# A change to a kernel

A Trainium2 kernel in Tile for eight cores. Each change is traced through the code before it is run; then its result is given, and at the end why.

## The inputs

From the reference program:

~~~python
kernel_name = 'mk_seq_postln_d1_jaxref_r8_0f6d5a'
~~~

The reference program's inputs, by name, type and shape, before any split over the cores:

~~~text
L0_attn_x: bfloat16 [2, 1024, 512]
L0_attn_Wq: bfloat16 [512, 512]
L0_attn_Wk: bfloat16 [512, 128]
L0_attn_Wv: bfloat16 [512, 128]
L0_attn_Wo: bfloat16 [512, 512]
L0_ffn_gate_w: bfloat16 [16, 512]
L0_ffn_w_gate_up: bfloat16 [16, 256, 512]
L0_ffn_w_down: bfloat16 [16, 512, 128]
L0_ffn_shared_w_gate_up: bfloat16 [1024, 512]
L0_ffn_shared_w_down: bfloat16 [512, 512]
~~~

## The kernel

This version passes the check below.

~~~python
import numpy as np
import ml_dtypes
from contextlib import ExitStack
import concourse.bass as bass
from concourse import mybir
AX = mybir.AxisListType.X
BF = mybir.dt.bfloat16
F16 = mybir.dt.float16
F32 = mybir.dt.float32
E = mybir.EngineType
ACTF = mybir.ActivationFunctionType
ALU = mybir.AluOpType
PSUM = bass.MemoryType.PSUM
ALL = ("core_a", "core_b", "hbm")
GROUPS = [list(range(8))]
S = 1024
D = 512
EPS = 1e-5
QK_SCALE = 0.125
EXP_SCALE = 0.25 / QK_SCALE**2
MAX_SCORE = 80.0
def input_shard_spec():
    return {
        "L0_attn_x": ("core_a", None, None),
        "L0_ffn_w_gate_up": (ALL, None, None),
        "L0_ffn_w_down": (ALL, None, None),
        "L0_ffn_shared_w_gate_up": (ALL, None),
        "L0_ffn_shared_w_down": (ALL, None),
    }
def _tables():
    inv = 1.0 / 10000.0 ** (np.arange(0, 16, 2, dtype=np.float64) / 16)
    ang = np.arange(S, dtype=np.float64)[None, :] * inv[:, None]
    cos, sin = np.cos(ang), np.sin(ang)
    tab = np.zeros((32, S), np.float64)
    for d in range(16):
        tab[d] = cos[d // 2]
        tab[16 + d] = sin[d // 2] * (1.0 if d % 2 == 0 else -1.0)
    tab = (np.tile(tab, (4, 1)) * QK_SCALE).astype(np.float16)
    p = np.arange(128)[:, None]
    i = np.arange(32)[None, :]
    per = []
    for c in range(4):
        mask = np.where(p <= 4 * i + c, 0.0, -1e30).astype(ml_dtypes.bfloat16).view(np.float16)
        per.append(np.concatenate([tab[:, 256 * c : 256 * c + 256], tab[:, c::4], mask], 1))
    ident = np.eye(128)
    perm = np.zeros((128, 128))
    for j in range(4):
        for d in range(16):
            perm[32 * j + d, 32 * j + d] = 1
            perm[32 * j + 16 + (d ^ 1), 32 * j + d] = 1
            perm[32 * j + (d ^ 1), 32 * j + 16 + d] = 1
            perm[32 * j + 16 + d, 32 * j + 16 + d] = 1
    groups = np.repeat(np.eye(4), 32, 0)
    cst = np.concatenate([ident, perm, groups], 1).astype(ml_dtypes.bfloat16)
    return np.ascontiguousarray(np.stack(per)), cst
def kernel(tc, ins, outs):
    nc = tc.nc
    x, Wq, Wk, Wv, Wo = (ins["L0_attn_" + n] for n in ("x", "Wq", "Wk", "Wv", "Wo"))
    gate_w, wgu, wd, sgu, sd = (
        ins["L0_ffn_" + n] for n in ("gate_w", "w_gate_up", "w_down", "shared_w_gate_up", "shared_w_down")
    )
    out = outs[0]
    per, cst = _tables()
    per_d = nc.inline_tensor(per, name="per_c")
    cst_d = nc.inline_tensor(cst, name="cst_c")
    pid = nc.partition_id()
    c = pid % 4
    ab = pid // 4
    with ExitStack() as st:
        const = st.enter_context(tc.tile_pool(name="const", bufs=1))
        att = st.enter_context(tc.tile_pool(name="att", bufs=1))
        early = st.enter_context(tc.tile_pool(name="early", bufs=1))
        first_cm = tc.tile_pool(name="first", bufs=1, reuse_waits="tile")
        first = first_cm.__enter__()
        misc = st.enter_context(tc.tile_pool(name="misc", bufs=2, space=PSUM))
        ybank = st.enter_context(tc.tile_pool(name="ybank", bufs=1, space=PSUM))
        start_cm = tc.tile_pool(name="start", bufs=5, space=PSUM, reuse_waits="tile")
        startp = start_cm.__enter__()
        st.enter_context(tc.manual_schedule(engines={E.PE, E.Pool, E.DVE, E.Activation}))
        def mt(shape, dt=F32):
            return misc.tile(shape, dt, tag="m", name="m")
        def ps_tile(shape, dt=F32):
            return startp.tile(shape, dt, tag="p", name="p")
        kg = [const.tile([128, 8, 256], F16, name=f"kg{G}") for G in range(2)]
        vg = const.tile([128, 8, 256], F16, name="vg")
        gs = const.tile([128, 8, 768], BF, name="gs")
        ge = [const.tile([128, 8, 1536], BF, name=f"ge{e}") for e in range(2)]
        every = [const.tile([128, 8, D], BF, name="ev0")] + [
            const.tile([128, 8, D // 2], BF, name=f"ev{h}") for h in (1, 2)
        ]
        shared = [kg[0], vg, kg[1], gs, *ge, *every]
        cc = st.enter_context(
            tc.collective(replica_groups=GROUPS, shared_outs=[t[:] for t in shared], sems=9)
        )
        def allgather(n, src):
            dst = shared[n]
            inc = cc.remote_dma_broadcast_einops(
                dst[:], src, remote_sem=cc.sems[n], repeat="R p f -> S p R f"
            )
            cc.wait_inc(cc.sems[n], inc, acquire=[dst[:]])
        cs = const.tile([128, 260], BF, name="cs")
        nc.scalar.dma_start(out=cs[:], in_=cst_d[:, :])
        ident, perm, groups = cs[:, 0:128], cs[:, 128:256], cs[:, 256:260]
        wk = first.tile([128, 4, 128], BF, name="wk")
        xk = first.tile([128, 2, D], BF, name="xk")
        nc.sync.dma_start(
            out=xk[:], in_=x[0, :, :].rearrange("(c b p) h -> c p b h", c=4, p=128)[bass.ds(c, 1)].squeeze(0)
        )
        nc.sync.dma_start(out=wk[:], in_=Wk[:, :].rearrange("(k p) n -> p k n", p=128))
        wv = first.tile([128, 4, 128], BF, name="wv")
        nc.sync.dma_start(out=wv[:], in_=Wv[:, :].rearrange("(k p) n -> p k n", p=128))
        pc = const.tile([128, 544], F16, name="pc")
        nc.sync.dma_start(out=pc[:], in_=per_d[:, :, :][bass.ds(c, 1)].squeeze(0))
        tk, tq, mk = pc[:, 0:256], pc[:, 256:512], pc[:, 512:544].bitcast(BF)
        wq = [first.tile([128, 4, 256], BF, name=f"wq{G}") for G in range(2)]
        def load_wq(G):
            nc.sync.dma_start(
                out=wq[G][:], in_=Wq[:, 256 * G : 256 * G + 256].rearrange("(k p) n -> p k n", p=128)
            )
        load_wq(0)
        xo = const.tile([128, 2, D], BF, name="xo")
        nc.sync.dma_start(
            out=xo[:], in_=x[0, :, :].rearrange("(t p c) h -> c p t h", c=4, p=128)[bass.ds(c, 1)].squeeze(0)
        )
        load_wq(1)
        sgu_n = early.tile([128, D], BF, name="sgu_n")
        nc.sync.dma_start(out=sgu_n[:], in_=sgu[:, :])
        sd_n = early.tile([64, D], BF, name="sd_n")
        nc.sync.dma_start(out=sd_n[:], in_=sd[:, :])
        zz = const.tile([128, 512], BF, name="zz")
        nc.vector.memset(zz[:], 0.0)
        pw = const.tile([128, 1], F32, name="pw")
        nc.gpsimd.memset(pw[:], -0.5)
        vaug = const.tile([128, 8, 8, 32], F16, name="vaug")
        nc.gpsimd.memset(vaug[:, :, :, 16:17], 1.0)
        KT = [att.tile([128, 4, S], F16, name=f"KT{G}") for G in range(2)]
        QT = [att.tile([128, 4, 256], F16, name=f"QT{G}") for G in range(2)]
        ptz = {off: att.tile([128, 16, 128], BF, name=f"ptz{off}") for off in (32, 64, 96)}
        for G, eng in ((0, nc.vector), (1, nc.gpsimd)):
            eng.memset(KT[G][:].rearrange("p j k -> p (j k)").bitcast(F32), 0.0)
        for off in ptz:
            nc.gpsimd.memset(ptz[off][:, :, 0:off], 0.0)
        def spin(n, alloc=ps_tile, w=256):
            ps = alloc([128, 512])
            for _ in range(n):
                nc.tensor.matmul(ps[:, 0:w], zz[:, 0:128], zz[:, 0:w], start=True, stop=True)
        spin(8, w=512)
        wkd = first.tile([128, 32, 2, 16], BF, name="wkd")
        wqd = first.tile([128, 32, 2, 16, 4], BF, name="wqd")
        wkd_v = wkd[:].rearrange("p (k G j) s d -> p k G (j s d)", k=4, G=2)
        wqd_v = wqd[:].rearrange("p (k G j) s d e -> p k G e (j s d)", k=4, G=2)
        for s_, eng in ((0, nc.vector.tensor_copy), (1, nc.scalar.copy)):
            eng(wkd[:, :, s_, :], wk[:].rearrange("p k (g d) -> p (k g) d", d=16))
        wqd_g = wqd[:].rearrange("p (k G j) s d e -> p G s k j d e", k=4, G=2)
        wq_g = [w[:].rearrange("p k (j e d) -> p k j d e", j=4, e=4) for w in wq]
        def dup_q(eng, G, s_, ks=range(4)):
            for k in ks:
                eng(wqd_g[:, G, s_, k], wq_g[G][:, k])
        def xposes(dst, src, engs):
            for b, eng in enumerate(engs):
                ps = ps_tile([128, 4, 128], BF)
                for k in range(4):
                    nc.tensor.transpose(ps[:, k, :], src[:, b, 128 * k : 128 * k + 128], ident)
                eng(dst[:, :, 128 * b : 128 * b + 128], ps[:])
        xkT = first.tile([128, 4, 256], BF, name="xkT")
        xposes(xkT, xk, [nc.vector.tensor_copy] * 2)
        spin(3)
        kab = first.tile([128, 2, 256], F16, name="kab")
        km = [first.tile([128, 256], F16, name=f"km{G}") for G in range(2)]
        vm = first.tile([128, 256], F16, name="vm")
        dup_q(nc.scalar.copy, 0, 1)
        def own_keys(G):
            ps = ps_tile([128, 256])
            for k in range(4):
                nc.tensor.matmul(ps[:], wkd_v[:, k, G], xkT[:, k, :], start=k == 0, stop=k == 3)
            nc.vector.tensor_mul(kab[:, G], ps[:], tk)
        def pair(G, eng):
            ps = ps_tile([128, 256])
            nc.tensor.matmul(ps[:], perm, kab[:, G], start=True, stop=True)
            eng(km[G][:], ps[:])
        own_keys(0)
        spin(4)
        dup_q(nc.vector.tensor_copy, 0, 0, (0,))
        pair(0, nc.vector.tensor_copy)
        own_keys(1)
        dup_q(nc.vector.tensor_copy, 0, 0, (1, 2, 3))
        xoT = first.tile([128, 4, 256], BF, name="xoT")
        xposes(xoT, xo, (nc.vector.tensor_copy, nc.scalar.copy))
        psv = ps_tile([128, 2, 128])
        for b in range(2):
            for k in range(4):
                nc.tensor.matmul(
                    psv[:, b, :], xkT[:, k, 128 * b : 128 * b + 128], wv[:, k, :], start=k == 0, stop=k == 3
                )
        nc.scalar.copy(vm[:], psv[:].rearrange("p b n -> p (b n)"))
        pair(1, nc.scalar.copy)
        allgather(0, km[0][:])
        allgather(1, vm[:])
        allgather(2, km[1][:])
        gu_n = early.tile([128, 4, D], BF, name="gu_n")
        nc.scalar.dma_start(out=gu_n[:], in_=wgu[:, :, :].rearrange("e (b p) h -> p (e b) h", p=128))
        wd_n = early.tile([128, 8, 128], BF, name="wd_n")
        nc.scalar.dma_start(out=wd_n[:], in_=wd[:, :, :].rearrange("e (b p) i -> p (e b) i", p=128))
        gw_n = early.tile([16, D], BF, name="gw_n")
        nc.scalar.dma_start(out=gw_n[:], in_=gate_w[:, :])
        wo = const.tile([128, 4, D], BF, name="wo")
        nc.scalar.dma_start(out=wo[:], in_=Wo[:, :].rearrange("(k p) n -> p k n", p=128))
        def keys(G, eng, js):
            src = kg[G][:].rearrange("p (a r) f -> p a r f", a=2)
            for j in js:
                rows = slice(32 * j, 32 * j + 32)
                eng(
                    KT[G][rows, j, :].rearrange("p (r t) -> p r t", r=4),
                    src[rows, bass.ds(ab, 1)].squeeze(1),
                )
        def queries(G, alloc):
            w = 1 if G == 0 else 2
            for e in range(4):
                if e % w == 0:
                    ps = alloc([128, w, 256])
                for k in range(4):
                    nc.tensor.matmul(ps[:, e % w, :], wqd_v[:, k, G, e], xoT[:, k, :], start=k == 0, stop=k == 3)
                if e % w == 0 and w == 2:
                    yield
                    continue
                nc.vector.tensor_mul(
                    QT[G][:, e + 1 - w : e + 1, :], ps[:], tq.unsqueeze(1).to_broadcast([128, w, 256])
                )
                yield
        q0 = queries(0, ps_tile)
        next(q0)
        next(q0)
        keys(0, nc.vector.tensor_copy, (0, 1))
        keys(0, nc.gpsimd.tensor_copy, (3,))
        keys(0, nc.scalar.copy, (2,))
        dup_q(nc.scalar.copy, 1, 1)
        for _ in q0:
            pass
        dup_q(nc.vector.tensor_copy, 1, 0)
        vgb = vg[:].rearrange("p (a r) f -> p a r f", a=2)[:, bass.ds(ab, 1)].squeeze(1)
        vgb = vgb.rearrange("p r (b g d) -> p (r b) g d", b=2, g=8)
        nc.vector.tensor_copy(vaug[:, :, :, 0:16], vgb)
        idf = const.tile([128, 128], F32, name="idf")
        nc.gpsimd.tensor_copy(idf[:], ident)
        ident16 = const.tile([128, 128], F16, name="ident16")
        nc.gpsimd.tensor_copy(ident16[:], ident)
        me = [early.tile([128, 1536], BF, name=f"me{e}") for e in range(2)]
        gT = const.tile([128, 4, 16], F32, name="gT")
        def expert_chunks():
            ms = early.tile([128, 768], BF, name="ms")
            ps = mt([128, 768], BF)
            for k in range(4):
                nc.tensor.transpose(ps[:, 128 * k : 128 * k + 128], sgu_n[:, 128 * k : 128 * k + 128], ident)
            for s in range(4):
                nc.tensor.transpose(
                    ps[:, 512 + 64 * s : 576 + 64 * s], sd_n[:, 128 * s : 128 * s + 128], ident[0:64, 0:64]
                )
            nc.vector.tensor_copy(ms[:], ps[:])
            allgather(3, ms[:])
            yield
            for e in range(2):
                ps = mt([128, 4, 2, 128], BF)
                for k in range(4):
                    for b in range(2):
                        nc.tensor.transpose(ps[:, k, b, :], gu_n[:, 2 * e + b, 128 * k : 128 * k + 128], ident)
                    if k == 1:
                        yield
                nc.vector.tensor_copy(me[e][:, 0:1024], ps[:].rearrange("p k b i -> p (k b i)"))
                yield
                ps = mt([128, 512], BF)
                for b in range(4):
                    nc.tensor.transpose(ps[:, 128 * b : 128 * b + 128], wd_n[:, 4 * e + b, :], ident)
                nc.vector.tensor_copy(me[e][:, 1024:1536], ps[:])
                allgather(4 + e, me[e][:])
                yield
            ps = mt([128, 4, 16], BF)
            for k in range(4):
                nc.tensor.transpose(ps[:, k, :], gw_n[:, 128 * k : 128 * k + 128], ident[0:16, 0:16])
            nc.vector.tensor_copy(gT[:], ps[:])
            yield
        sgu_g = gs[:, :, 0:512].rearrange("p r (k i) -> p r k i", k=4)
        sd_g = gs[:, :, 512:768].rearrange("p r (s h) -> p s r h", s=4)
        gu_g = [g[:, :, 0:1024].rearrange("p r (k i) -> p r k i", k=4) for g in ge]
        wd_g = [g[:, :, 1024:1536] for g in ge]
        start_cm.__exit__(None, None, None)
        def units(half):
            if half == 0:
                return [(half, G, kbs) for G in range(2) for kbs in ((0,), (1,), (2, 3))]
            return [(half, G, kbs) for G in range(2) for kbs in ((0,), (1,), (2,), (3,), (4,), (5,), (6, 7))]
        on = [att.tile([128, 2, 16, 16], F16, name=f"on{h}") for h in range(2)]
        class Attn:
            def __init__(self, spool, pvpool):
                self.spool, self.pvpool = spool, pvpool
                self.pts = {}
            @staticmethod
            def geom(u):
                half, G, kbs = u
                pos = 0
                for kb in kbs:
                    off = max(0, 32 * kb - 128 * half)
                    yield kb, off, 128 - off, 32 * kb >= 128 * half, pos
                    pos += 4 * (128 - off)
            def scores(self, u, jp):
                half, G, kbs = u
                sp = self.spool.tile([128, 2, 512], F32, name="sp")
                def cols(a, pos, n):
                    return sp[:, a, pos : pos + 4 * n].rearrange("p (e n) -> p e n", e=4)
                blocks = list(self.geom(u))
                for a in range(2):
                    todo = [(kb, off, n, diag, pos, m) for m in (0, 1) for kb, off, n, diag, pos in blocks if diag or not m]
                    for x_, (kb, off, n, diag, pos, m) in enumerate(todo):
                        flags = dict(start=x_ == 0, stop=x_ == len(todo) - 1)
                        if m:
                            nc.tensor.matmul(
                                cols(a, pos, n)[:, :, 0:32], ident, mk.unsqueeze(1).to_broadcast([128, 4, 32]), **flags
                            )
                        else:
                            nc.tensor.matmul(
                                cols(a, pos, n),
                                KT[G][:, 2 * jp + a, 128 * kb : 128 * kb + 128],
                                QT[G][:, :, 128 * half + off : 128 * half + 128],
                                **flags,
                            )
                for kb, off, n, diag, pos in self.geom(u):
                    w = pos + 4 * n
                    if jp == 0:
                        self.pts[u, kb] = ptz[off] if off else att.tile([128, 16, 128], BF, name="pt", tag="pt", bufs=3)
                    nc.scalar.activation(
                        self.pts[u, kb][:, 8 * jp : 8 * jp + 8, off:128].rearrange("p (a e) n -> p a e n", a=2),
                        sp[:, :, pos:w].rearrange("p a (e n) -> p a e n", e=4),
                        ACTF.Exp,
                        scale=EXP_SCALE,
                    )
            def values(self, u):
                half, G, kbs = u
                if kbs[0] == 0:
                    self.pv = self.pvpool.tile([128, 16, 32], F32, name="pv")
                last = kbs[-1] == (3 if half == 0 else 7)
                for kb, off, n, diag, pos in self.geom(u):
                    pt = self.pts[u, kb]
                    for j in range(4):
                        for e in range(4):
                            nc.tensor.matmul(
                                self.pv[:, 4 * j + e, 0:17],
                                pt[:, 4 * j + e, :],
                                vaug[:, kb, 4 * G + j, 0:17],
                                start=kb == 0 and j == 0 and e == 0,
                                stop=last and kb == kbs[-1] and j == 3 and e == 3,
                            )
                if last:
                    rs = att.tile([128, 16], F32, name="rs", bufs=2)
                    nc.vector.reciprocal(rs[:], self.pv[:, :, 16])
                    nc.vector.tensor_mul(
                        on[half][:, G], self.pv[:, :, 0:16], rs[:].unsqueeze(2).to_broadcast([128, 16, 16])
                    )
        def layernorm(dst, src, lo=0, hi=None):
            stt = work.tile([128, 6], F32, name="stt")
            nc.vector.bn_stats(stt[:], src)
            mv = work.tile([128, 2], F32, name="mv")
            nc.vector.bn_aggr(mv[:], stt[:])
            rstd = work.tile([128, 1], F32, name="rstd")
            nc.gpsimd.tensor_scalar_add(rstd[:], mv[:, 1:2], EPS)
            nc.gpsimd.tensor_tensor(rstd[:], rstd[:], pw[:], ALU.pow)
            def apply():
                for d, s in zip(dst, [src] if len(dst) == 1 else [src[:, 0:256], src[:, 256:512]]):
                    nc.vector.tensor_scalar(d, s, mv[:, 0:1], rstd[:], ALU.subtract, ALU.mult)
            return apply
        class Post:
            def __init__(self, half, alloc):
                self.half, self.alloc = half, alloc
            def flip(self):
                of = on[self.half][:].rearrange("p G h d -> p (G h d)")
                ps = self.alloc([128, 4, 128], F16)
                idh = ident16[:]
                for k in range(4):
                    nc.tensor.transpose(ps[:, k, :], of[:, 128 * k : 128 * k + 128], idh)
                oT = work.tile([128, 4, 128], F16, name="oT")
                (nc.scalar.copy if self.half else nc.vector.tensor_copy)(oT[:], ps[:])
                self.oT = oT
            def proj(self):
                ps = self.alloc([128, 512], F32)
                for k in range(4):
                    nc.tensor.matmul(ps[:], self.oT[:, k, :], wo[:, k, :], start=k == 0, stop=k == 3)
                r = work.tile([128, 512], F32, name="r", tag="r")
                nc.vector.tensor_add(r[:], ps[:], xo[:, self.half, :])
                self.x1 = work.tile([128, 512], F32, name="x1")
                self.ln = layernorm([self.x1[:]], r[:])
            def xT(self):
                ps = self.alloc([128, 4, 128], F32)
                for k in range(4):
                    nc.tensor.transpose(ps[:, k, :], self.x1[:, 128 * k : 128 * k + 128], idf[:])
                self.x1T = work.tile([128, 4, 128], F16, name="x1T")
                x1Tf = self.x1Tf = work.tile([128, 4, 128], F32, name="x1Tf", bufs=1)
                if self.half:
                    nc.scalar.copy(self.x1T[:], ps[:])
                    nc.vector.tensor_copy(x1Tf[:], ps[:])
                else:
                    nc.vector.tensor_copy(x1Tf[:], ps[:])
                    nc.vector.tensor_copy(self.x1T[:], x1Tf[:])
            def route(self):
                lg = self.alloc([128, 16], F32)
                for k in range(4):
                    nc.tensor.matmul(lg[:], self.x1Tf[:, k, :], gT[:, k, :], start=k == 0, stop=k == 3)
                l = work.tile([128, 16], F32, name="l")
                nc.vector.tensor_copy(l[:], lg[:])
                m8 = work.tile([128, 8], F32, name="m8")
                nc.vector.max(m8[:], l[:])
                nm = work.tile([128, 1], F32, name="nm")
                nc.vector.tensor_scalar_mul(nm[:], m8[:, 0:1], -1.0)
                p = work.tile([128, 16], F32, name="p")
                nc.scalar.activation(p[:], l[:], ACTF.Exp, bias=nm[:])
                self.rt = l, m8, p
            def route2(self):
                l, m8, p = self.rt
                pm = work.tile([128, 16], F32, name="pm")
                den = work.tile([128, 1], F32, name="den")
                nc.vector.scalar_tensor_tensor(
                    pm[:], l[:], m8[:, 1:2], p[:], ALU.is_ge, ALU.mult, accum_out=den[:]
                )
                rd = work.tile([128, 1], F32, name="rd")
                nc.vector.reciprocal(rd[:], den[:])
                self.cb = work.tile([128, 16], BF, name="cb")
                nc.vector.tensor_scalar(self.cb[:], pm[:], rd[:], 0.5, ALU.mult, ALU.mult)
            def cT(self):
                ps = self.alloc([16, 128], BF)
                nc.tensor.transpose(ps[:], self.cb[:], ident)
                self.cbT = work.tile([16, 128], BF, name="cbT")
                nc.vector.tensor_copy(self.cbT[:], ps[:])
                self.cw = work.tile([128, 2, 8, 128], BF, name="cw")
            def cwb(self, q):
                ps = self.alloc([128, 4, 128], F32)
                for i in range(4):
                    e = 2 * (4 * (q % 2) + i) + q // 2
                    nc.tensor.matmul(ps[:, i, :], ident[0:16, e : e + 1].to_broadcast([16, 128]), self.cbT[:], start=True, stop=True)
                (nc.scalar.copy if self.half else nc.vector.tensor_copy)(self.cw[:, q // 2, 4 * (q % 2) : 4 * (q % 2) + 4, :], ps[:])
        class Ffn:
            def __init__(self, post, gpool, ypool):
                self.post, self.gpool, self.ypool = post, gpool, ypool
                self.gu = []
                self.deep = False
            def gate_up(self, batch, which, q):
                if q == 0:
                    self.gu = self.gu[:which] + [self.gpool()]
                dst = self.gu[which]
                for k in range(4):
                    if batch == 0:
                        lw = sgu_g[:, 4 * which + q, k, :]
                    else:
                        lw = gu_g[(batch - 1) // 2][:, 4 * ((batch - 1) % 2) + q, k, 128 * which : 128 * which + 128]
                    nc.tensor.matmul(
                        dst[:, 128 * q : 128 * q + 128], lw, self.post.x1T[:, k, :], start=k == 0, stop=k == 3
                    )
                if which == 1 and q == 1:
                    self.s2 = work.tile([128, 512], BF, name="s2")
                    nc.vector.scalar_tensor_tensor(self.s2[:], self.th[:], 1.0, self.gu[0], ALU.add, ALU.mult)
                    if batch:
                        b = batch - 1
                        cwv = self.post.cw[:, b // 2, 4 * (b % 2) : 4 * (b % 2) + 4, :]
                        s3 = work.tile([128, 512], BF, name="s3")
                        nc.vector.tensor_mul(s3[:], self.s2[:], cwv.rearrange("p e t -> p (e t)"))
                        self.s2 = s3
                if q < 3:
                    return
                if which == 0:
                    th = work.tile([128, 512], BF, name="th")
                    nc.scalar.activation(th[:], dst, ACTF.Tanh, scale=0.5)
                    self.th = th
                    return
                a = work.tile([128, 4, 128], BF, name="a")
                af = a[:].rearrange("p e t -> p (e t)")
                if batch == 0:
                    nc.vector.scalar_tensor_tensor(af, self.s2[:], 0.5, dst, ALU.mult, ALU.mult)
                else:
                    for h in (0, 1) if batch == 4 and self.post.half else (slice(0, 512),):
                        h = slice(256 * h, 256 * h + 256) if isinstance(h, int) else h
                        nc.vector.tensor_mul(af[:, h], self.s2[:, h], dst[:, h])
                self.a = a
            def down(self, batch, q, a):
                if batch == 0:
                    if q == 0:
                        self.y = self.ypool()
                    rhs = sd_g[:, q]
                else:
                    b = batch - 1
                    rhs = wd_g[b // 2][:, 4 * (b % 2) + q, :]
                nc.tensor.matmul(
                    self.y, a[:, q, :], rhs, start=batch == 0 and q == 0, stop=batch == 4 and q == 3
                )
            def chunks(self):
                prev = None
                for batch in range(6):
                    g = [("g", batch, 0, q) for q in range(4)] if batch < 5 else []
                    u = [("g", batch, 1, q) for q in range(4)] if batch < 5 else []
                    pa = prev
                    dn = [("d", batch - 1, q, pa) for q in range(4)] if pa is not None else []
                    ch = g + u + dn if self.deep else g + dn + u
                    for i, t in enumerate(ch):
                        if t[0] == "g":
                            self.gate_up(*t[1:])
                        else:
                            self.down(*t[1:])
                        yield
                    prev = self.a
            def finish(self, pieces):
                r2 = work.tile([128, 512], F32, name="r2", tag="r")
                nc.vector.tensor_add(r2[:], self.y, self.post.x1[:])
                fin = work.tile([128, 512], BF, name="fin")
                w = 512 // len(pieces)
                parts = [fin[:, w * i : w * i + w] for i in range(len(pieces))]
                layernorm(parts, r2[:])()
                half = self.post.half
                for i, (n, part) in enumerate(zip(pieces, parts)):
                    allgather(n, part)
                for i, n in enumerate(pieces):
                    for b in range(2):
                        nc.sync.dma_start(
                            out=out[b, 512 * half : 512 * half + 512, w * i : w * i + w].rearrange(
                                "(p c) h -> p c h", c=4
                            ),
                            in_=shared[n][:, 4 * b : 4 * b + 4, :],
                        )
        def take(gen, n):
            for _ in range(n):
                if next(gen, "end") == "end":
                    return False
            return True
        def yalloc(shape, dt=F32):
            return ybank.tile(shape, dt, tag="y", name="y")
        post = [Post(0, mt), Post(1, None)]
        def ytile():
            return ybank.tile([128, 512], F32, tag="y", name="y")[:]
        fA = Ffn(post[0], lambda: mt([128, 512])[:], ytile)
        pa = post[0]
        def ffn_a():
            pa.alloc = yalloc
            fA.deep = True
            yield from fA.chunks()
        seq = units(0) + units(1)
        n_a = len(units(0))
        ex = expert_chunks()
        fill = ffn_a()
        sq = [att.tile([128, 2, S], BF, name=f"sq{G}") for G in range(2)]
        flag = att.tile([1, 1], mybir.dt.int32, name="flag")
        mwide = att.tile([128, 224], BF, name="mwide")
        def squares(G):
            q = QT[G][:].rearrange("p e q -> p (e q)")
            nc.vector.tensor_mul(sq[G][:, 0], q, q)
            k = kg[G][:].rearrange("p (a r) f -> p a r f", a=2)[:, bass.ds(ab, 1)].squeeze(1)
            nc.vector.tensor_mul(sq[G][:, 1].rearrange("p (r t) -> p r t", r=4), k, k)
        def norms():
            ps = mt([128, 2, 16, 4])
            for i in range(32):
                X, G, ch = i // 16, i // 8 % 2, i % 8
                nc.tensor.matmul(
                    ps[:, X, i % 16, :], sq[G][:, X, 128 * ch : 128 * ch + 128], groups, start=i == 0, stop=i == 31
                )
            mx = att.tile([128, 2], F32, name="mx")
            nc.vector.reduce_max(mx[:], ps[:].rearrange("p x c j -> p x (c j)"), axis=AX)
            return mx
        def bound(mx):
            ps = mt([1, 2, 128])
            for X in range(2):
                nc.tensor.matmul(ps[:, X, :], mx[:, X : X + 1], idf[:], start=X == 0, stop=X == 1)
            m2 = att.tile([1, 2], F32, name="m2")
            nc.vector.reduce_max(m2[:], ps[:], axis=AX)
            pr = att.tile([1, 1], F32, name="pr")
            nc.vector.tensor_mul(pr[:], m2[:, 0:1], m2[:, 1:2])
            nc.vector.tensor_single_scalar(flag[:], pr[:], (MAX_SCORE / EXP_SCALE) ** 2, ALU.is_le)
        step = tc.alloc_semaphore("step")
        xs = att.tile([128, 6], F32, name="xs")
        def exact_attention(half, alloc):
            nkb = 4 if half == 0 else 8
            banks = [alloc([128, 512]), alloc([128, 512])]
            pt = sq[0][:].rearrange("p x (k q) -> p (x k) q", q=128).bitcast(F16)
            ptT = sq[1][:].rearrange("p x (k q) -> p (x k) q", q=128).bitcast(F16)
            pn = pt.rearrange("p k q -> p (k q)")
            nb = nkb // 4
            V, A, P = nc.vector, nc.scalar, nc.tensor
            per_head = 6 + 4 * nb
            heads = [(G, h) for G in range(2) for h in range(16)]
            def at_step(eng, n, *insts):
                eng.wait_ge(step, n)
                for i in insts:
                    last = i()
                last.then_inc(step, 1)
            def scores(G, e, j):
                for g in range(nb):
                    diag = [kb for kb in range(4 * g, 4 * g + 4) if 32 * kb >= 128 * half]
                    last = P.matmul(
                        banks[g][:],
                        QT[G][:, bass.ds(e, 1), 128 * half : 128 * half + 128].squeeze(1),
                        KT[G][:, bass.ds(j, 1), 512 * g : 512 * g + 512].squeeze(1),
                        start=True,
                        stop=not diag,
                    )
                    for kb in diag:
                        off = 32 * kb - 128 * half
                        last = P.matmul(
                            banks[g][:, 128 * (kb % 4) : 128 * (kb % 4) + 128],
                            mwide[:, 96 - off : 224 - off],
                            ident,
                            start=False,
                            stop=kb == diag[-1],
                        )
                return last
            def turned(g):
                return banks[g][:, 0:256].bitcast(F16).rearrange("p (b q) -> p b q", b=4)
            def flips(g):
                for b in range(4):
                    last = P.transpose(turned(g)[:, b, :], pt[:, 4 * g + b, :], ident16[:])
                return last
            def mix(G, j):
                for kb in range(nkb):
                    last = P.matmul(
                        banks[0][:, 0:17],
                        ptT[:, kb, :],
                        vaug[:, kb, bass.ds(4 * G + j, 1), 0:17].squeeze(1),
                        start=kb == 0,
                        stop=kb == nkb - 1,
                    )
                return last
            with tc.tile_critical(name=f"exact{half}", sync_engine=E.DVE):
                at_step(V, 0, lambda: V.memset(mwide[:, 0:96], -1e30))
                at_step(V, 1, lambda: V.tensor_copy(mwide[:, 96:128], mk))
                at_step(V, 2, lambda: V.memset(mwide[:, 128:224], 0.0))
                at_step(V, 3, lambda: V.memset(xs[:], -1e30))
                for n, (G, h) in enumerate(heads):
                    t = 5 + per_head * n
                    for g in range(nb):
                        at_step(V, t + g, lambda: V.reduce_max(xs[:, g : g + 1], banks[g][:], axis=AX))
                    t += nb
                    at_step(V, t, lambda: V.tensor_max(xs[:, 2:3], xs[:, 0:1], xs[:, 1:2]))
                    at_step(V, t + 1, lambda: V.tensor_scalar_mul(xs[:, 3:4], xs[:, 2:3], -EXP_SCALE))
                    t += 2
                    for g in range(nb):
                        at_step(
                            A,
                            t + g,
                            lambda: A.activation(
                                pn[:, 512 * g : 512 * g + 512],
                                banks[g][:],
                                ACTF.Exp,
                                scale=EXP_SCALE,
                                bias=xs[:, 3:4],
                            ),
                        )
                    t += nb
                    for g in range(nb):
                        at_step(V, t + 2 * g + 1, lambda: V.tensor_copy(ptT[:, 4 * g : 4 * g + 4, :], turned(g)))
                    t += 2 * nb + 1
                    at_step(V, t, lambda: V.reciprocal(xs[:, 4:5], banks[0][:, 16:17]))
                    at_step(
                        V,
                        t + 1,
                        lambda: V.tensor_scalar_mul(on[half][:, G, h, :], banks[0][:, 0:16], xs[:, 4:5]),
                    )
                V.wait_ge(step, 4 + per_head * len(heads))
                V.sem_clear(step)
                for G in range(2):
                    with nc.Fori(0, 16, engines=[E.PE]) as h:
                        t = 4 + per_head * (h + 16 * G)
                        at_step(P, t, lambda: scores(G, h % 4, h // 4))
                        for g in range(nb):
                            at_step(P, t + 3 + 2 * nb + 2 * g, lambda: flips(g))
                        at_step(P, t + 3 + 4 * nb, lambda: mix(G, h // 4))
        with tc.tile_pool(name="spool", bufs=2, space=PSUM, reuse_waits="tile") as spool, tc.tile_pool(
            name="pvpool", bufs=1, space=PSUM, reuse_waits="tile"
        ) as pvpool:
            at = Attn(spool, pvpool)
            at.scores(seq[0], 0)
            at.scores(seq[0], 1)
            q1 = queries(1, mt)
            take(q1, 2)
            at.scores(seq[1], 0)
            keys(1, nc.gpsimd.tensor_copy, range(4))
            side = [pa.route, pa.route2, pa.cT] + [lambda q=q: pa.cwb(q) for q in range(4)]
            for i, u in enumerate(seq):
                if i + 1 < len(seq):
                    at.scores(seq[i + 1], 1)
                at.values(u)
                if i + 2 < len(seq):
                    at.scores(seq[i + 2], 0)
                if i == 0:
                    take(q1, 3)
                    first_cm.__exit__(None, None, None)
                    work = st.enter_context(tc.tile_pool(name="work", bufs=2, reuse_waits="tile"))
                    squares(0)
                elif i <= 5:
                    take(ex, (1, 2, 1, 0, 1)[i - 1])
                    if i == 1:
                        squares(1)
                    elif i == 3:
                        mx = norms()
                    elif i == 4:
                        bound(mx)
                    elif i == 5:
                        safe = nc.values_load(flag[:], engines=[E.PE, E.Activation, E.DVE], min_val=0, max_val=1)
                elif i == 6:
                    take(ex, 1)
                    with tc.If(safe == 0):
                        exact_attention(0, mt)
                    pa.flip()
                elif i == 7:
                    take(ex, 1)
                    pa.proj()
                elif i == 8:
                    take(ex, 2)
                elif i == 9:
                    pa.ln()
                    pa.xT()
                else:
                    if i > 10 and side:
                        side.pop(0)()
                    take(fill, 2)
        with tc.tile_pool(name="xpool", bufs=5, space=PSUM, reuse_waits="tile") as xpool:
            def xt(shape, dt=F32):
                return xpool.tile(shape, dt, tag="x", name="x")
            p = post[1]
            p.alloc = xt
            fA.gpool, fA.deep = (lambda: xt([128, 512])[:]), True
            fB = Ffn(p, fA.gpool, ytile)
            fB.deep = True
            gB = fB.chunks()
            with tc.If(safe == 0):
                exact_attention(1, xt)
            def rest():
                while take(fill, 1):
                    yield
                for _ in range(8):
                    take(gB, 1)
                    yield
            r = rest()
            for f, n in (
                (p.flip, 3),
                (p.proj, 9),
                (lambda: p.ln(), 4),
                (p.xT, 5),
                (p.route, 6),
                (p.route2, 4),
                (p.cT, 3),
                (lambda: p.cwb(0), 2),
                (lambda: p.cwb(1), 2),
                (lambda: p.cwb(2), 2),
                (lambda: p.cwb(3), 0),
            ):
                f()
                take(r, n)
            while take(r, 1):
                pass
            fA.finish([6])
            for _ in gB:
                pass
            fB.finish([7, 8])
~~~

## The check

Each version is built for the chip and then run in the instruction-level simulator with its race detector on. The run must end, and the outputs must be finite and agree with the reference within bounds. A version can fail by a data race, a semaphore race, a deadlock, NaN or inf, wrong values, a read of memory that it has not written, or a refusal by the build. The simulator fills memory that was never written with NaN and refuses most reads of bytes that still belong to an earlier tile. Tile gives a tile its slot at its first write; tiles of one tag take their slots in the order in which the code first writes them, while other ready work may be reordered; a deadlock over slots is found when the kernel is built. The race detector takes semaphore waits and drains, with what follows from them, as order. Queue order serves between TensorE's matmuls and transposes, except in the row-tile case below; on another engine it does not order a compute instruction's write after an earlier compute instruction's read, whatever the distance. It also counts as data races, when nothing orders them, two engines on one PSUM bank and 32-partition quadrant, reads included; two matmuls from different row tiles of one tiling mode into one bank and quadrant; and two Pool instructions in which different Q7 cores both read or both write the same 16 partitions, the cores being counted from each operand's start partition. A wait on an engine's compute instruction covers its earlier compute instructions. Most reads of SBUF or PSUM bytes last written under another tensor's name are refused, padding included.

## Change 1, to the kernel above

~~~diff
--- before.py
+++ after.py
@@ -292,6 +292,7 @@
             def __init__(self, spool, pvpool):
                 self.spool, self.pvpool = spool, pvpool
                 self.pts = {}
+                self.tiled = ()
             @staticmethod
             def geom(u):
                 half, G, kbs = u
@@ -307,6 +308,7 @@
                     return sp[:, a, pos : pos + 4 * n].rearrange("p (e n) -> p e n", e=4)
                 blocks = list(self.geom(u))
                 for a in range(2):
+                    rows = slice(64 * jp + 32 * a, 64 * jp + 32 * a + 32) if u in self.tiled else slice(0, 128)
                     todo = [(kb, off, n, diag, pos, m) for m in (0, 1) for kb, off, n, diag, pos in blocks if diag or not m]
                     for x_, (kb, off, n, diag, pos, m) in enumerate(todo):
                         flags = dict(start=x_ == 0, stop=x_ == len(todo) - 1)
@@ -317,8 +319,8 @@
                         else:
                             nc.tensor.matmul(
                                 cols(a, pos, n),
-                                KT[G][:, 2 * jp + a, 128 * kb : 128 * kb + 128],
-                                QT[G][:, :, 128 * half + off : 128 * half + 128],
+                                KT[G][rows, 2 * jp + a, 128 * kb : 128 * kb + 128],
+                                QT[G][rows, :, 128 * half + off : 128 * half + 128],
                                 **flags,
                             )
                 for kb, off, n, diag, pos in self.geom(u):
@@ -667,6 +669,7 @@
             name="pvpool", bufs=1, space=PSUM, reuse_waits="tile"
         ) as pvpool:
             at = Attn(spool, pvpool)
+            at.tiled = seq[11:]
             at.scores(seq[0], 0)
             at.scores(seq[0], 1)
             q1 = queries(1, mt)
@@ -677,6 +680,8 @@
             for i, u in enumerate(seq):
                 if i + 1 < len(seq):
                     at.scores(seq[i + 1], 1)
+                if i > 10 and side:
+                    side.pop(0)()
                 at.values(u)
                 if i + 2 < len(seq):
                     at.scores(seq[i + 2], 0)
@@ -709,9 +714,9 @@
                     pa.ln()
                     pa.xT()
                 else:
-                    if i > 10 and side:
+                    if side:
                         side.pop(0)()
-                    take(fill, 2)
+                    take(fill, 3 if i < 12 else 4)
         with tc.tile_pool(name="xpool", bufs=5, space=PSUM, reuse_waits="tile") as xpool:
             def xt(shape, dt=F32):
                 return xpool.tile(shape, dt, tag="x", name="x")
~~~

### Trace

1. The diff by hunk.
 - Hunk 1: `self.tiled = ()` in `Attn`.
 - Hunk 2: `rows`, which is 32 partitions at `64 * jp + 32 * a` for tiled units and all 128 otherwise.
 - Hunk 3: the score matmul reads `KT[G][rows, ...]` and `QT[G][rows, ...]` and writes the `sp` banks.
 - Hunk 4: `at.tiled = seq[11:]`.
 - Hunk 5: an extra `side.pop(0)()` before `at.values(u)` for i > 10. It touches tags `m` and `y` and the `work` tiles.
 - Hunk 6: `if side` from i = 10, and `take(fill, 3 if i < 12 else 4)` in place of 2.

2. Which units are tiled? `units(0)` gives 6 and `units(1)` gives 14, so `seq` has 20. Index 11 is (1, 0, (5,)), index 12 is (1, 0, (6, 7)), and 13..19 are the G = 1 units of half 1. `scores(seq[11], 0)` runs at i = 9 and `scores(seq[11], 1)` at i = 10, both after `at.tiled` is set. The two jp halves agree.

3. Does a 32-row contraction give the same sum? `keys` writes `KT[G][rows, j, :]` with `rows = slice(32 * j, 32 * j + 32)`. Every other row of column block j stays at the memset zero. With j = 2*jp + a, the new slice starts at 64*jp + 32*a = 32*j, the same block. `QT` is written over all 128 partitions by `tensor_mul`, and its partition order is (j s d) with 32 rows per j. The dropped products were zero times finite values, so the result is unchanged.

4. Are the operands legal? lhsT is [32, 128], rhs is [32, 4, n], and the output is [128, 4, n] with at most 512 fp32 in one bank. Both operands start at the same partition: 0 or 32 for jp = 0, 64 or 96 for jp = 1. The Trainium skill's TensorE page allows row positions 0/32/64/96 and reports four 32-row tiles running at once. The output starts at partition 0 with 128 columns, so the positions are (0,0), (32,0), (64,0) and (96,0).

5. Can two row tiles meet in one bank? `sp` is [128, 2, 512] F32, which is two banks, and `a` selects the bank. So a = 0 and a = 1, which are different row tiles and may overlap, write different banks. Allocations run (0,0), (0,1), (1,0), (1,1), (2,0)..., so with `bufs=2` jp = 0 always takes one slot and jp = 1 the other. A bank therefore sees one row tile only: 0, 32, 64 or 96. Reuse of a slot also waits for the Exp that reads it. No pair forms.

6. What of the mask matmul? For (5,) the bank gets a 32-row score matmul with start, then `ident` with K = 128 and start=False. For (6, 7) the order is score 6 (start), score 7, mask 6, mask 7. Is score followed by mask a cross-row-tile pair? The mask uses the full array, a different tiling mode, while the rule concerns different row tiles of one mode. The Trainium skill's PSUM page states that matmuls start and complete in program order, so the mask adds after the score. The two scores of (6, 7) share one row tile. Score 6 writes columns 0..255 and score 7 columns 256..383. Score 7 finds its bits clear and overwrites, then the masks accumulate. This closes, though it rests on the full-array case not being a row tile of the same mode.

7. Does Exp wait for both banks? It reads `sp[:, :, pos:w]`, written by a = 0 and a = 1. A wait on the last PE instruction covers the earlier ones, so both are covered.

8. `cwb` contracts K = 16, also a tile at row 0, and now sits nearer the tiled scores. Its output is the `y` bank, never an `sp` bank. All four of its matmuls use row tile 0. The next `y` tile waits for the copy. Closed.

9. The side order, by hand.
 - i = 10: route, then 3 chunks.
 - i = 11: route2, values, cT, then 3 (6 in total).
 - i = 12: cwb0, values, cwb1, then 4 (10).
 - i = 13: cwb2, values, cwb3, then 4 (14).
 - i = 14: 4 (18). i = 19 ends at 38.

 Route now runs before the first `take(fill, ...)`, so `pa.alloc` is still `mt`, not `yalloc`. Its `lg` takes a `misc` slot. `xT`'s tile was the previous user and `gu[0]` the next. `lg` is read by the copy into `l` before `gu[1]` needs that slot again, so program order holds. `gT` is written by the eighth `ex` chunk at i = 8, before route.

10. Does `y` deadlock? With `bufs=1`, the long-lived `self.y` is first written by `down(0, 0)`. With `deep`, batch 0 has 8 chunks and batch 1 has 8 gate/up chunks, so `down(0, 0)` is chunk 17, at i = 14. All of cT and cwb0..3 are emitted by i = 13, before it. There is no cycle.

11. Is `cw` ready? Its first reader is batch 1, which = 1, q = 1, which is chunk 14 at i = 13. cwb0 ran at i = 12. Batch 2's reader is chunk 26, later still. Closed.

12. The `misc` slots: gu[0] of a batch is last read at `s2` (chunk 6 of the batch), and the next batch's gu[0] is first written at chunk 9 for batch 0, later for others. gu[1] ends with `a` at chunk 8. Every reuse follows its readers in program order. Experts' tiles ended at i = 8.

13. The state at the pool change: 38 = 8 + 12 + 12 + 6, so batch 3 is inside its `up` part with q = 0, 1 written to gu[1] in `misc`. `misc` stays open under `st`. `fA.gpool` is replaced, but `self.gu` keeps the old tile. The later q = 2, 3 use start=True, which clears bits and not data, and the finished columns are not accumulated again. `exact_attention(1, xt)` in between uses `xpool` only. `s3` and the open `y` group simply stay live across the `If`.

14. `rest()` now has 60 - 38 = 22 fill chunks, then 8 of `gB`. Takes after flip, proj, ln, xT reach 3, 12, 16, 21. Element 22 ends fill and element 23 is gB's first chunk, in route's takes. Does it need `p.x1T` too early? `p.xT` was called before elements 17..21, so it exists. Elements 23..30 are batch 0, which uses no `cw`. The remaining takes find `r` exhausted and return.

15. Buffers at that point: gB batch 0 holds two `xt` tiles of five, and p.route, p.cT and p.cwb hold one each briefly. `a` has two buffers; fA's a_4 is consumed by element 22 and fB's a_0 is made at element 30. fB's `y` is first written at its chunk 17, after `fA.finish([6])`. The `cw` of post 1 is written before the final `for _ in gB`. Closed.

16. The weights at the faster pace: batch 3 reads `ge[1]` from chunk 33 (i = 18), while `allgather(5, ...)` is issued at i = 7 on every core and carries `acquire`. No gather depends on a later chunk.

17. Weighing: no fault was found. The riskiest new access is the 32-row score matmul, concurrent with its neighbour in another row tile. It closes because `sp[:, a, ...]` gives each row tile its own bank. The remaining doubt is how the builder accepts a start at partition 96, and the score-to-mask pair. The forecast is that the version passes.

Verdict before the run: it passes the check (chance of passing: 83 in 100).

### Result

The version passed the check.

## Why change 1 passed

A near version deadlocked:

~~~text
concourse.bass_interp.DeadlockException: Deadlock detected!
Tile y_1702 (needed by I-1703, InstMatmult from kernel.py::436) is waiting for a slot of tag 'y' (without tag= or offset=, a tile's tag is its name) of pool 'ybank' (bufs=1); all of that tag's slots are held by y_1670.
If the tiles on a line above must be live at the same time, raise bufs= for their tag or give some of them another tag.
Core 0, ins I-1704, InstMatmult from kernel.py::436 deadlocked waiting for instruction I-1703, InstMatmult from kernel.py::436 to start in instruction I-1704
[cut]
~~~

From that version to this one:

~~~diff
--- before.py
+++ after.py
@@ -681,4 +681,6 @@
                 if i + 1 < len(seq):
                     at.scores(seq[i + 1], 1)
+                if i > 10 and side:
+                    side.pop(0)()
                 at.values(u)
                 if i + 2 < len(seq):
@@ -713,8 +715,7 @@
                     pa.xT()
                 else:
-                    for _ in range(1 + (i % 2)):
-                        if i > 10 and side:
-                            side.pop(0)()
-                    take(fill, 4)
+                    if side:
+                        side.pop(0)()
+                    take(fill, 3 if i < 12 else 4)
         with tc.tile_pool(name="xpool", bufs=5, space=PSUM, reuse_waits="tile") as xpool:
             def xt(shape, dt=F32):
~~~

The easiest break is the `ybank` pool, tag `y`, `bufs=1`. Once `fill` has started, `pa.alloc` is `yalloc`, so `cT` and each `cwb` take that slot briefly. `down(0, 0)` takes it through `ytile` and keeps it until `fA.finish([6])` reads `self.y`. With `deep`, that is chunk 17 (8 of batch 0, then 8 gate/up of batch 1). Every `cwb` must therefore be issued earlier.

Here `side` pops at i = 10, twice at i = 11, 12 and 13, so `cwb(3)` runs at i = 13 after 10 chunks. `take(fill, 3 if i < 12 else 4)` reaches 3, 6, 10, 14, 18, so chunk 17 falls at i = 14.

The near version took 4 from i = 10 and popped 2, 1, 2, 1 at i = 11..14. Sixteen chunks were done after i = 13, chunk 17 came at i = 14, and `cwb(3)` came at i = 15. The message fits: `y_1702`, wanted by a matmul, waits while `y_1670` holds the only slot. It does not name the functions, but counted from the hunk headers line 436 is the matmul in `cwb`. Only `cwb(3)` was issued after `down(0, 0)`, and `self.y` is the only `y` tile held that long. The rule is in the message and the code's `bufs=1`.

The original kernel was protected by `take(fill, 2)`: `cwb(3)` at i = 17, chunk 17 at i = 18.

The trace in hindsight. The forecast was right. Step 10 decided it: `cT` and `cwb` all come before `down(0, 0)`, chunk 17 at i = 14; its counts recompute.

Step 1 is false where the extra pop "touches tags `m` and `y`": with the new order that line pops route2, `cwb(0)` and `cwb(2)`, so only `y` among the PSUM tags; `route`, which takes `m`, is popped at i = 10 by the later hunk.

Step 6 rested on a reading of tiling modes for the 32-row score followed by the full-array mask, and step 17 left open the start at partition 96. The pass settles both for the checker only; neither is run on a chip.

To carry over. When side work and an accumulating chain share a one-slot PSUM tag, and a change alters how fast either advances, count the step at which the chain first writes its long-lived tile and check that every short user of the tag is issued before it, or after the chain's tile has been read for the last time.
